# A change to a kernel

A Trainium2 kernel in raw Bass. Each change is traced through the code before it is run; then its result is given, and at the end why.

## The inputs

From the reference program:

~~~python
kernel_name = 'mk_xattn_ffn_d1_seqx_r8_db92a5'
~~~

The reference program's inputs, by name, type and shape:

~~~text
x: float32 [8, 128, 512]
ctx_4096: float32 [8, 128, 512]
L0_xattn_Wq: float32 [512, 4096]
L0_xattn_Wk: float32 [512, 512]
L0_xattn_Wv: float32 [512, 512]
L0_xattn_Wo: float32 [4096, 512]
L0_ffn_weight: float32 [512, 512]
L0_ffn_bias: float32 [512]
L0_ffn_gate_w: float32 [8, 512]
L0_ffn_in_channel_scale: float32 [8, 512]
L0_ffn_out_channel_scale: float32 [8, 512]
~~~

## The kernel

This version passes the check below. Parts that the changes do not touch are left out, as marked.

~~~python
import concourse.bass as bass
from concourse import mybir
from contextlib import ExitStack
HI, LO = 0, 1
TERMS = ((HI, HI), (HI, LO), (LO, HI))
def xattn_ffn(nc, x, ctx, wq, wk, wv, wo, ffn_w, ffn_b, gate_w, in_cs, out_cs, out):
    fp32 = mybir.dt.float32
    f32r = mybir.dt.float32r
    ALU = mybir.AluOpType
    ACT = mybir.ActivationFunctionType
    AX = mybir.AxisListType
    P = 128
    B, T, D = x.shape
    HC = D // P
    HEADS = wq.shape[1] // P
    G = wk.shape[1] // P
    QH = 4
    QUADS = HEADS // G // QH
    KEYS = 2 * T
    KC = KEYS // P
    E = gate_w.shape[0]
    HALF = 4
    NHALF = B // HALF
    UNITS = NHALF * QH
    PRE_UNITS = 2 * B + 2 * G * NHALF
    SCALE = float(P) ** -0.5
    EPS = 1e-5
    OS = 4
    LEAD = 3
    NB = KEYS // 32
    QB = P // 32
    es = ExitStack()
    with es:
        def sb(stack, name, shape, dt=fp32):
            return stack.enter_context(nc.sbuf_tensor(name, shape, dt))
        def sem(name):
            return es.enter_context(nc.semaphore(name))
        k_park = nc.dram_tensor("k_park", (G, P, B, 2, KEYS), fp32).ap()
        v_park = nc.dram_tensor("v_park", (G, P, B, 2, KC, P), fp32).ap()
        p_park = nc.dram_tensor("p_park", (4, QB, P, KC * QH * 32), fp32).ap()
        r_park = nc.dram_tensor("r_park", (4, P * QH), fp32).ap()
        xT = sb(es, "xT", [P, 2, HC, B * T], f32r)
        acc = sb(es, "acc", [P, B, D])
        wq_pair = sb(es, "wq_pair", [P, 2, HC, QH * P], f32r)
        raw_a = sb(es, "raw_a", [P, HC, D])
        raw_b = sb(es, "raw_b", [P, QH, D])
        ident = sb(es, "ident", [P, P])
# ... lines 48 to 54 left out
        rstd = sb(es, "rstd", [P, 2 * B])
        neg_half = sb(es, "neg_half", [P, 1])
        gate_raw = sb(es, "gate_raw", [P, D])
        scales = sb(es, "scales", [P, 2, D], f32r)
        nmax = sb(es, "nmax", [P, 2, 2])
        esum = sb(es, "esum", [P, 2, QH])
        rsum = sb(es, "rsum", [P, 2, QH])
        bias_b = sb(es, "bias_b", [P, D])
        gateT = sb(es, "gateT", [P, HC, E])
        with ExitStack() as pre:
            wv_pair = sb(pre, "wv_pair", [P, 2, HC, D], f32r)
            craw = sb(pre, "craw", [P, B, D])
            cT = sb(pre, "cT", [P, 2, HC, B * T], f32r)
# ... lines 68 to 70 left out
        with ExitStack() as att:
            kg = sb(att, "kg", [P, B, 2, KEYS], f32r)
            vg = sb(att, "vg", [P, B, 2, KC, P], f32r)
            qT = sb(att, "qT", [P, 2, QH, B * T], f32r)
            wo_pair = sb(att, "wo_pair", [P, 2, QH, D], f32r)
            prob = sb(att, "prob", [P, 2, 2, KEYS])
            p_turned = sb(att, "p_turned", [P, 2, NB, QH, 32])
            p_high = sb(att, "p_high", [P, QB, KC, QH * 32], f32r)
            r_all = sb(att, "r_all", [P, 2, P, QH])
            p_low = sb(att, "p_low", [P, 2, QB, KC, QH * 32], f32r)
            oT = sb(att, "oT", [P, 2, QH, T], f32r)
            gmin = sb(att, "gmin", [P, 1])
            gbias = sb(att, "gbias", [P, 1])
            gfac = sb(att, "gfac", [P, B])
            gexp = sb(att, "gexp", [P, E])
            gsum = sb(att, "gsum", [P, 1])
            grec = sb(att, "grec", [P, 1])
            route3 = sb(att, "route3", [P, P])
            routeT = sb(att, "routeT", [P, T], f32r)
        with ExitStack() as fin:
            yT = sb(fin, "yT", [P, 2, HC, T])
            oscale = sb(fin, "oscale", [P, OS, D])
        sgnT = wq_pair[:, HI]
        z_pair = wq_pair[:, LO].rearrange("p (n s) (c t) -> p n s c t", n=2, c=HC)
        bank = [es.enter_context(nc.psum_tensor(f"bank{i}", [P, 512], fp32)) for i in range(8)]
        s_bank, t_bank, proj_bank = bank[0:2], bank[2:4], bank[6:8]
        av_bank, wo_bank = bank[4], bank[5]
        router_bank = t_bank * (B // 2)
        oscale_bank = [proj_bank[0]] * B
        prod_bank = [proj_bank[1]] * (B - 3) + [wo_bank, s_bank[0]]
        last_prod = [s_bank[1], av_bank]
        x_in = [sem(f"x_in{b}") for b in range(B)]
        c_in = [sem(f"c_in{b}") for b in range(B)]
        wv_in = [sem(f"wv_in{c}") for c in range(HC)]
        wk_in, wq_in, wo_in, gate_in, bias_in, scales_in = (
# ... lines 106 to 112 left out
        zeroed, const_ready = sem("zeroed"), sem("const_ready")
# ... lines 114 to 121 left out
        proj_ready, proj_hi, proj_lo = sem("proj_ready"), sem("proj_hi"), sem("proj_lo")
        first_hi, first_lo = sem("first_hi"), sem("first_lo")
        s_ready, max_ready, exp_ready, turned, p_parked, p_in, r_parked, r_in = (
            [sem(f"{n}{p}") for p in range(2)]
            for n in ("s_ready", "max_ready", "exp_ready", "turned", "p_parked", "p_in", "r_parked",
                      "r_in"))
        rsum_ready, o_scaled = sem("rsum_ready"), sem("o_scaled")
        p_hi, p_lo, av_ready, o_hi, o_lo, wo_ready, wo_free, acc_ready = (
            sem(n) for n in ("p_hi", "p_lo", "av_ready", "o_hi", "o_lo", "wo_ready", "wo_free",
                             "acc_ready"))
        sgn_step, sgn_ready, sgnt_ready, sgnt_copied, gatet_ready, gatet_copied = (
            sem(n) for n in ("sgn_step", "sgn_ready", "sgnt_ready", "sgnt_copied", "gatet_ready",
                             "gatet_copied"))
        yt_ready, yt_copied, logit_ready, gmin_ready, gbias_ready, gexp_ready, route_ready = (
            sem(n) for n in ("yt_ready", "yt_copied", "logit_ready", "gmin_ready", "gbias_ready",
                             "gexp_ready", "route_ready"))
        gsum_ready, grec_ready, gfac_ready = (sem(n) for n in ("gsum_ready", "grec_ready", "gfac_ready"))
# ... lines 139 to 147 left out
        def count(g, per_quad, qd, k):
            return g * (QUADS * per_quad) + (per_quad * qd + k)
        def quad_after(g, qd, k):
            return (g, qd + k) if qd + k < QUADS else (g + 1, qd + k - QUADS)
        def step_after(g, qd, t, k):
            return (g, qd, t + k) if t + k < B else (*quad_after(g, qd, 1), t + k - B)
        def pairs(g, qd, t):
            return g * (QUADS * B // 2) + (B // 2 * qd + t // 2 + 1)
        def head_cols(h):
            return slice(h * P, (h + 1) * P)
        def steps(g, qd, k):
            return g * (QUADS * B) + (B * qd + k + 1)
        def open_loop(engine, *semaphores):
            for s in semaphores:
                engine.sem_inc(s, 1)
        @block.sync
        def _(sp):
            wq_v = wq.rearrange("(c p) n -> p c n", p=P)
            wo_v = wo.rearrange("(h p) n -> p h n", p=P)
            def words(pair):
                return pair.bitcast(fp32)
            def load_x(b):
                sp.dma_start(acc[:, b, :], x[b]).then_inc(x_in[b], 16)
            def load_c(b):
                sp.dma_start(craw[:, b, :], ctx[b]).then_inc(c_in[b], 16)
            def load_wq(g, quad, c):
                cols = bass.ds(g * (QUADS * QH * P) + quad * QH * P, QH * P)
                sp.dma_start(raw_a[:, c, :], wq_v[:, c, cols]).then_inc(wq_in, 16)
            def load_wo(g, quad, h):
                head = bass.ds(g * (QUADS * QH) + quad * QH + h, 1)
                sp.dma_start(raw_b[:, h, :], wo_v[:, head, :].rearrange("p a n -> p (a n)")
                             ).then_inc(wo_in, 16)
            def load_k(g, b):
                sp.dma_start(words(kg[:, b, :, :]), k_park[g, :, b, :, :]).then_inc(k_in[b], 16)
            def load_v(g, b):
                sp.dma_start(words(vg[:, b, :, :, :]), v_park[g, :, b, :, :, :]).then_inc(v_in[b], 16)
# ... lines 184 to 239 left out
            def park_p(g, qd, t):
                for p in range(2):
                    sp.wait_ge(turned[p], steps(g, qd, t + 1))
                sp.dma_start(p_park[t % 4].rearrange("i (r j) e -> (i r) (j e)", j=QB),
                             p_turned[:, t % 2].rearrange("p k h q -> p (k h q)")
                             ).then_inc(p_parked[t % 2], 16)
                sp.wait_ge(rsum_ready, steps(g, qd, t + 1))
                sp.dma_start(r_park[t % 4].rearrange("(q h) -> q h", h=QH), rsum[:, t % 2]
                             ).then_inc(r_parked[t % 2], 16)
            def fetch_p(g, qd, t, first=False):
                sp.wait_ge(p_parked[t % 2], 16 * pairs(g, qd, t))
                if not first:
                    sp.wait_ge(av_ready, steps(g, qd, t - 1))
                sp.dma_start(words(p_low[:, t % 2]).rearrange("p i c q -> p i (c q)"),
                             p_park[t % 4].rearrange("i p e -> p i e")).then_inc(p_in[t % 2], 16)
            def fetch_r(g, qd, t, first=False):
                sp.wait_ge(r_parked[t % 2], 16 * pairs(g, qd, t))
                if not first:
                    sp.wait_ge(o_scaled, steps(g, qd, t - 2))
                sp.dma_start(r_all[:, t % 2].rearrange("p q h -> p (q h)"),
                             r_park[t % 4].rearrange("(a n) -> a n", a=1).broadcast_to((P, P * QH))
                             ).then_inc(r_in[t % 2], 16)
            park_p(0, 0, 0)
            fetch_p(0, 0, 0, first=True)
            fetch_r(0, 0, 0, first=True)
            park_p(0, 0, 1)
            fetch_p(0, 0, 1, first=True)
            def step(g, qd, t, last):
                final = last and qd == QUADS - 1
                first = g == 0 and qd == 0 and t == 0
                if not first and not (final and t + 1 >= B):
                    fetch_p(*step_after(g, qd, t, 1))
                if not (final and t + LEAD - 1 >= B):
                    park_p(*step_after(g, qd, t, LEAD - 1))
                if not (final and t + 1 >= B):
                    fetch_r(*step_after(g, qd, t, 1), first)
                if not final:
                    for h in {1: (0, 1), 5: (2,), 6: (3,)}.get(t, ()):
                        sp.wait_ge(wo_lo, count(g, QH, qd, QH))
                        load_wo(*quad_after(g, qd, 1), h)
                    ng, nqd = quad_after(g, qd, 1)
                    for c in {2: (0, 1), 3: (2,), 4: (3,)}.get(t, ()):
                        sp.wait_ge(wq_lo, count(ng, QH, nqd, QH))
                        if last:
                            sp.dma_start(raw_a[:, c, :], ffn_w[c * P:(c + 1) * P, :]).then_inc(ffn_in[c], 16)
                        else:
                            load_wq(*quad_after(g, qd, 2), c)
                if qd == QUADS - 1 and not last:
                    for p in range(2):
                        sp.wait_ge(s_ready[p], steps(g, qd, t + 1))
                    sp.wait_ge(av_ready, steps(g, qd, t + 1))
                    load_k(g + 1, t)
                    load_v(g + 1, t)
            def group(g, last):
                for qd in range(QUADS):
                    for t in range(B):
                        step(g, qd, t, last)
# ... lines 297 to 306 left out
        @block.gpsimd
        def _(pool):
            open_loop(pool, p_lo)
            pool.memset(ident[:, :], 0.0).then_inc(zeroed, 1)
            pool.memset(neg_half[:, :], -0.5).then_inc(const_ready, 1)
            pool.memset(scales[:, :, :].bitcast(fp32), 0.0).then_inc(zeroed, 1)
            pool.wait_ge(zeroed, 1)
            pool.affine_select(out=ident[:, :], in_=ident[:, :], compare_op=ALU.not_equal, fill=1.0,
                               base=0, pattern=[[-1, P]], channel_multiplier=1
                               ).then_inc(const_ready, 1)
            def split_lo(pair, raw, c, hi_sem, hi_count, lo_sem):
                pool.wait_ge(hi_sem, hi_count)
                nc.gpsimd.tensor_tensor(pair[:, LO, c, :], raw[:, c, :], pair[:, HI, c, :],
                                        ALU.subtract).then_inc(lo_sem, 1)
            def make_rstd(i):
                sign = 1.0 if i < B else -1.0
                col = slice(i, i + 1)
                pool.wait_ge(mv_ready, i + 1)
                nc.gpsimd.tensor_scalar(vare[:, col], mv[:, i, 1:2], EPS, None, ALU.add
                                        ).then_inc(rstd_step, 1)
                pool.wait_ge(rstd_step, 3 * i + 1)
                nc.gpsimd.tensor_tensor(rstd0[:, col], vare[:, col], neg_half[:, :], ALU.pow
                                        ).then_inc(rstd_step, 1)
                pool.wait_ge(rstd_step, 3 * i + 2)
                nc.gpsimd.tensor_scalar(nwt[:, col], rstd0[:, col], rstd0[:, col], vare[:, col],
                                        ALU.mult, ALU.mult).then_inc(rstd_step, 1)
                pool.wait_ge(rstd_step, 3 * i + 3)
                nc.gpsimd.tensor_scalar(nwt3[:, col], nwt[:, col], -0.5 * sign, 1.5 * sign, ALU.mult,
                                        ALU.add).then_inc(rstd_ready, 1)
                pool.wait_ge(rstd_ready, 2 * i + 1)
                nc.gpsimd.tensor_tensor(rstd[:, col], rstd0[:, col], nwt3[:, col], ALU.mult
                                        ).then_inc(rstd_ready, 1)
            pool.wait_ge(const_ready, 2)
            for b in range(B):
                make_rstd(b)
# ... lines 342 to 345 left out
            def bias_add(b):
                pool.wait_ge(y_ready, B + b + 1)
                nc.gpsimd.tensor_tensor(acc[:, b], acc[:, b], bias_b[:, :], ALU.add
                                        ).then_inc(bias_added, 1)
            def ffn_add(b):
                pool.wait_ge(scaled_ready, b + 1)
                pool.wait_ge(bias_added, b + 1)
                nc.gpsimd.tensor_tensor(acc[:, b], acc[:, b], oscale[:, b % OS], ALU.add
                                        ).then_inc(out_ready, 1)
            def p_rest(g, qd, t):
                pool.wait_ge(p_hi, steps(g, qd, t + 1))
                part = p_low[:, t % 2].rearrange("p i c q -> p (i c q)")
                nc.gpsimd.tensor_tensor(part, part.bitcast(fp32),
                                        p_high[:, :].rearrange("p i c q -> p (i c q)"),
                                        ALU.subtract).then_inc(p_lo, 1)
            def wq_rest(g, qd, h):
                cols = head_cols(h)
                pool.wait_ge(wq_hi, count(g, QH, qd, h + 1))
                nc.gpsimd.tensor_tensor(wq_pair[:, LO, :, cols], raw_a[:, :, cols],
                                        wq_pair[:, HI, :, cols], ALU.subtract).then_inc(wq_lo, 1)
            def wo_rest(g, qd, h):
                pool.wait_ge(wo_hi, count(g, QH, qd, h + 1))
                nc.gpsimd.tensor_tensor(wo_pair[:, LO, h, :], raw_b[:, h, :], wo_pair[:, HI, h, :],
                                        ALU.subtract).then_inc(wo_lo, 1)
# ... lines 370 to 383 left out
            def step(g, qd, t, last):
                if t == 0:
                    for h in range(QH):
                        wo_rest(g, qd, h)
                p_rest(*step_after(g, qd, t, 1))
                if t >= B - 3 and not last:
                    wq_rest(*quad_after(g, qd, 2), t - (B - 3))
                if t == 1 and not (last and qd == QUADS - 1):
                    wq_rest(*quad_after(g, qd, 1), 3)
                if last and qd == QUADS - 2 and 3 <= t < 3 + HC:
                    sgn(t - 3)
            def final_step(t):
                g, qd = G - 1, QUADS - 1
                if t + 1 < B:
                    p_rest(g, qd, t + 1)
                make_rstd(B + t - 1)
                if t >= 2:
                    bias_add(t - 2)
                if t >= 4:
                    ffn_add(t - 4)
            def group(g, last):
                for qd in range(QUADS):
                    for t in range(B):
                        if last and qd == QUADS - 1 and t > 0:
                            final_step(t)
                        else:
                            step(g, qd, t, last)
# ... lines 411 to 428 left out
        def _(act):
            open_loop(act, *exp_ready, p_hi, o_hi)
            def copy(dst, src):
                return nc.scalar.activation(dst, src, ACT.Copy)
            def split_hi(pair, raw, c, sem_):
                copy(pair[:, HI, c, :], raw[:, c, :]).then_inc(sem_, 1)
            def xt_half(b):
                act.wait_ge(xt_ready, b + 1)
                copy(xT[:, HI, :, b * T:(b + 1) * T],
                     t_bank[0][:, :].rearrange("p (c t) -> p c t", c=HC)).then_inc(xt_hi, 1)
            def ct_half(b):
                act.wait_ge(ct_ready, b + 1)
                copy(cT[:, HI, :, b * T:(b + 1) * T],
                     t_bank[1][:, :].rearrange("p (c t) -> p c t", c=HC)).then_inc(ct_hi, 1)
# ... lines 443 to 500 left out
            def exps(g, qd, t, p, first=False):
                act.wait_ge(max_ready[p], steps(g, qd, t + 1))
                act.wait_ge(turned[p], steps(g, qd, t))
                if not first:
                    act.wait_ge(rsum_ready, steps(g, qd, t - 1))
                for j in range(2):
                    h = 2 * p + j
                    ins = nc.scalar.activation(prob[:, p, j], s_bank[p][:, j * KEYS:(j + 1) * KEYS],
                                               ACT.Exp, bias=nmax[:, p, j:j + 1],
                                               accum_out=esum[:, t % 2, h:h + 1])
                ins.then_inc(exp_ready[p], 1)
            def p_half(g, qd, t, first=False):
                act.wait_ge(p_in[t % 2], 16 * pairs(g, qd, t))
                if not first:
                    act.wait_ge(av_ready, steps(g, qd, t))
                    act.wait_ge(p_lo, steps(g, qd, t))
                copy(p_high[:, :].rearrange("p i c q -> p (i c q)"),
                     p_low[:, t % 2].bitcast(fp32).rearrange("p i c q -> p (i c q)")).then_inc(p_hi, 1)
            def wq_half(g, qd, h):
                cols = head_cols(h)
                if h == 0:
                    act.wait_ge(wq_in, 16 * count(g, HC, qd, HC))
                act.wait_ge(proj_ready, count(g, UNITS, qd, PRE_UNITS + QH + h + 1 - UNITS))
                copy(wq_pair[:, HI, :, cols], raw_a[:, :, cols]).then_inc(wq_hi, 1)
# ... lines 525 to 532 left out
            def o_half(g, qd, t):
                act.wait_ge(o_scaled, steps(g, qd, t))
                act.wait_ge(wo_ready, steps(g, qd, t))
                copy(oT[:, HI].rearrange("p h (i q) -> p h i q", i=QB),
                     av_bank[:, :].rearrange("p (i h q) -> p h i q", i=QB, h=QH)).then_inc(o_hi, 1)
            def sgn_copy(c):
                act.wait_ge(sgnt_ready, c + 1)
                copy(sgnT[:, c, :], proj_bank[c % 2][:, :]).then_inc(sgnt_copied, 1)
            def routet_copy(b):
                act.wait_ge(routet_ready, b + 1)
                act.wait_ge(oscale_ready, b)
                copy(routeT[:, :], router_bank[b][:, 0:T]).then_inc(routet_copied, 1)
            def oscale_copy(b):
                act.wait_ge(oscale_ready, b + 1)
                if b >= OS:
                    act.wait_ge(out_ready, b - OS + 1)
                act.wait_ge(gfac_ready, b + 1)
                nc.scalar.activation(oscale[:, b % OS], oscale_bank[b][:, :], ACT.Copy,
                                     scale=gfac[:, b:b + 1]).then_inc(oscale_copied, 1)
            def z_half(b):
                act.wait_ge(z_ready, b + 1)
                if b >= 2:
                    act.wait_ge(ffn_ready, b - 1)
                copy(z_pair[:, b % 2, HI], router_bank[b][:, :].rearrange("p (c t) -> p c t", c=HC)
                     ).then_inc(z_hi, 1)
            def yt_copy(b):
                act.wait_ge(yt_ready, b + 1)
                if b >= 2:
                    act.wait_ge(z_ready, b - 1)
                    act.wait_ge(logit_ready, b - 1)
                copy(yT[:, b % 2], router_bank[b][:, :].rearrange("p (c t) -> p c t", c=HC)
                     ).then_inc(yt_copied, 1)
            def gate_exp(b):
                act.wait_ge(gbias_ready, b + 1)
                if b >= 1:
                    act.wait_ge(gsum_ready, b)
                nc.scalar.activation(gexp[:, :], router_bank[b][:, 0:E], ACT.Exp, bias=gbias[:, :],
                                     scale=rstd[:, B + b:B + b + 1]).then_inc(gexp_ready, 1)
            def step(g, qd, t, last):
                final, ahead = last and qd == QUADS - 1, step_after(g, qd, t, LEAD)
                if t == 0:
                    wo_half(g, qd, 0)
                    wo_half(g, qd, 1)
                    wo_half(g, qd, 2)
                o_half(g, qd, t)
                if t == 0:
                    wo_half(g, qd, 3)
                exps(*ahead, 0)
                p_half(*step_after(g, qd, t, 1))
                if t >= B - 3 and not last:
                    wq_half(*quad_after(g, qd, 2), t - (B - 3))
                if t == 1 and not final:
                    wq_half(*quad_after(g, qd, 1), 3)
                if not final:
                    q_half(*quad_after(g, qd, 1), t)
                exps(*ahead, 1)
                if final:
                    sgn_copy(0)
                    sgn_copy(1)
            def ffn_norm(b):
                i = B + b
                if b == 0:
                    act.wait_ge(sgn_ready, HC)
                elif b >= 2:
                    act.wait_ge(yt_ready, b - 1)
                act.wait_ge(mv_ready, i + 1)
                nc.scalar.activation(y[:, i % 2], acc[:, b, :], ACT.Identity, bias=mv[:, i, 0:1],
                                     scale=-1.0).then_inc(y_ready, 1)
            def final_step(t):
                g, qd = G - 1, QUADS - 1
                if t >= 3:
                    z_half(t - 3)
                    oscale_copy(t - 3)
                ffn_norm(t - 1)
                o_half(g, qd, t)
                if t >= 2:
                    gate_exp(t - 2)
                if t + 1 < B:
                    p_half(g, qd, t + 1)
                if t + LEAD < B:
                    exps(g, qd, t + LEAD, 0)
                if t == 1:
                    sgn_copy(2)
                    sgn_copy(3)
                if t + LEAD < B:
                    exps(g, qd, t + LEAD, 1)
                if t >= 2:
                    routet_copy(t - 2)
                yt_copy(t - 1)
            def group(g, last):
                for qd in range(QUADS):
                    for t in range(B):
                        if last and qd == QUADS - 1 and t > 0:
                            final_step(t)
                        else:
                            step(g, qd, t, last)
# ... lines 629 to 652 left out
            routet_copy(B - 1)
            oscale_copy(B - 2)
            z_half(B - 1)
            oscale_copy(B - 1)
        @block.vector
        def _(dve):
            open_loop(dve, *max_ready, rsum_ready, *turned, o_lo, acc_ready)
            def subtract(dst, a, b):
                return nc.vector.tensor_tensor(dst, a, b, ALU.subtract)
            def layer_stats(i, b):
                nc.vector.bn_stats(stats[:, i % 2], acc[:, b, :]).then_inc(stats_ready, 1)
                dve.wait_ge(stats_ready, i + 1)
                nc.vector.bn_aggr(mv[:, i], stats[:, i % 2]).then_inc(mv_ready, 1)
            def layer_norm(i, b):
                dve.wait_ge(rstd_ready, 2 * i + 2)
                nc.vector.tensor_scalar(y[:, i % 2], acc[:, b, :], mv[:, i, 0:1], rstd[:, i:i + 1],
                                        ALU.subtract, ALU.mult).then_inc(y_ready, 1)
            def xt_rest(b):
                dve.wait_ge(xt_hi, b + 1)
                part = xT[:, :, :, b * T:(b + 1) * T]
                subtract(part[:, LO], t_bank[0][:, :].rearrange("p (c t) -> p c t", c=HC),
                         part[:, HI]).then_inc(xt_lo, 1)
            def ct_rest(b):
                dve.wait_ge(ct_hi, b + 1)
                part = cT[:, :, :, b * T:(b + 1) * T]
                subtract(part[:, LO], t_bank[1][:, :].rearrange("p (c t) -> p c t", c=HC),
                         part[:, HI]).then_inc(ct_lo, 1)
# ... lines 680 to 707 left out
            for u in range(G * NHALF):
                if u == 6:
                    dve.wait_ge(scales_hi, 3)
                    subtract(scales[32:32 + E], y[32:32 + E], scales[32:32 + E]).then_inc(scales_ready, 1)
                for kc in range(KC):
                    n = 2 * B + 2 * u + kc
# ... lines 714 to 717 left out
            def q_rest(g, qd, u, first=False):
                half, h = divmod(u, QH)
                done = 0
                if first and u == QH - 1:
                    done = T
                    dve.wait_ge(first_hi, 1)
                    nc.vector.scalar_tensor_tensor(qT[:, LO, h, 0:T], proj_bank[u % 2][:, 0:T], SCALE,
                                                   qT[:, HI, h, 0:T], ALU.mult, ALU.subtract
                                                   ).then_inc(first_lo, 1)
                dve.wait_ge(proj_hi, count(g, UNITS, qd, PRE_UNITS + u + 1))
                cols = slice(half * 512 + done, (half + 1) * 512)
                nc.vector.scalar_tensor_tensor(qT[:, LO, h, cols], proj_bank[u % 2][:, done:512], SCALE,
                                               qT[:, HI, h, cols], ALU.mult, ALU.subtract
                                               ).then_inc(proj_lo, 1)
            def row_max(g, qd, t, p):
                dve.wait_ge(s_ready[p], steps(g, qd, t + 1))
                nc.vector.tensor_reduce(nmax[:, p], s_bank[p][:, :].rearrange(
                    "p (h k) -> p h k", h=2), AX.X, ALU.max, negate=True).then_inc(max_ready[p], 1)
            def row_recip(g, qd, t, first=False):
                for p in range(2):
                    dve.wait_ge(exp_ready[p], steps(g, qd, t + 1))
                if not first:
                    dve.wait_ge(r_parked[t % 2], 16 * pairs(g, qd, t) - 16)
                nc.vector.reciprocal(rsum[:, t % 2], esum[:, t % 2]).then_inc(rsum_ready, 1)
            def turn(g, qd, t, p, first=False):
                dve.wait_ge(exp_ready[p], steps(g, qd, t + 1))
                if not first:
                    dve.wait_ge(p_parked[t % 2], 16 * pairs(g, qd, t) - 16)
                nc.vector.transpose(
                    p_turned[:, t % 2, :, 2 * p:2 * p + 2, :].rearrange("p k h q -> p h k q"),
                    prob[:, p].rearrange("p h (k e) -> p h k e", e=32)).then_inc(turned[p], 1)
            def accumulate(g, qd, t):
                dve.wait_ge(wo_ready, steps(g, qd, t + 1))
                nc.vector.tensor_tensor(acc[:, t], wo_bank[:, :], acc[:, t], ALU.add
                                        ).then_inc(acc_ready, 1)
            def o_scale(g, qd, t):
                dve.wait_ge(av_ready, steps(g, qd, t + 1))
                dve.wait_ge(r_in[t % 2], 16 * pairs(g, qd, t))
                o = av_bank[:, :].rearrange("p (i h q) -> p i h q", i=QB, h=QH)
                nc.vector.tensor_tensor(o, o, r_all[:, t % 2].rearrange("p (i q) h -> p i h q", i=QB),
                                        ALU.mult).then_inc(o_scaled, 1)
            def o_rest(g, qd, t):
                dve.wait_ge(o_hi, steps(g, qd, t + 1))
                subtract(oT[:, LO].rearrange("p h (i q) -> p h i q", i=QB),
                         av_bank[:, :].rearrange("p (i h q) -> p h i q", i=QB, h=QH),
                         oT[:, HI].rearrange("p h (i q) -> p h i q", i=QB)).then_inc(o_lo, 1)
            def ffn_stats(b):
                dve.wait_ge(acc_ready, steps(G - 1, QUADS - 1, b + 1))
                layer_stats(B + b, b)
            def z_make(b):
                dve.wait_ge(iscale_ready, b + 1)
                nc.vector.tensor_tensor(router_bank[b][:, :], router_bank[b][:, :],
                                        yT[:, b % 2].rearrange("p c t -> p (c t)"), ALU.mult
                                        ).then_inc(z_ready, 1)
            def z_rest(b):
                dve.wait_ge(z_hi, b + 1)
                subtract(z_pair[:, b % 2, LO],
                         router_bank[b][:, :].rearrange("p (c t) -> p c t", c=HC),
                         z_pair[:, b % 2, HI]).then_inc(z_lo, 1)
            def gate_max(b):
                dve.wait_ge(logit_ready, b + 1)
                nc.vector.tensor_reduce(gmin[:, :], router_bank[b][:, 0:E], AX.X, ALU.min
                                        ).then_inc(gmin_ready, 1)
                dve.wait_ge(gmin_ready, b + 1)
                dve.wait_ge(rstd_ready, 2 * (B + b) + 2)
                if b >= 1:
                    dve.wait_ge(gexp_ready, b)
                nc.vector.tensor_scalar(gbias[:, :], gmin[:, :], rstd[:, B + b:B + b + 1], -1.0, ALU.mult,
                                        ALU.mult).then_inc(gbias_ready, 1)
            def gate_route(b):
                dve.wait_ge(gexp_ready, b + 1)
                if b >= 1:
                    dve.wait_ge(routet_ready, b)
                blocks = route3[:, :].bitcast(f32r).rearrange("p (r e) -> p r e", r=4)
                nc.vector.tensor_scalar(blocks[:, 0:2, 0:E],
                                        gexp[:, :].unsqueeze(1).to_broadcast([P, 2, E]),
                                        1.0, None, ALU.mult).then_inc(route_hi, 1)
                dve.wait_ge(route_hi, b + 1)
                subtract(blocks[:, 2, 0:E], gexp[:, :], blocks[:, 0, 0:E]).then_inc(route_ready, 1)
            def gate_factor(b):
                nc.vector.tensor_reduce(gsum[:, :], gexp[:, :], AX.X, ALU.add).then_inc(gsum_ready, 1)
                dve.wait_ge(gsum_ready, b + 1)
                nc.vector.reciprocal(grec[:, :], gsum[:, :]).then_inc(grec_ready, 1)
                dve.wait_ge(grec_ready, b + 1)
                nc.vector.tensor_scalar(gfac[:, b:b + 1], grec[:, :], grec[:, :],
                                        rstd[:, B + b:B + b + 1], ALU.mult, ALU.mult
                                        ).then_inc(gfac_ready, 1)
            def ffn_scale(b):
                dve.wait_ge(ffn_ready, b + 1)
                dve.wait_ge(oscale_copied, b + 1)
                nc.vector.tensor_tensor(oscale[:, b % OS], prod_bank[b][:, :], oscale[:, b % OS], ALU.mult
                                        ).then_inc(scaled_ready, 1)
# ... lines 810 to 820 left out
            def step(g, qd, t, last):
                final, ahead = last and qd == QUADS - 1, step_after(g, qd, t, LEAD)
                o_scale(g, qd, t)
                row_max(*ahead, 0)
                o_rest(g, qd, t)
                turn(*ahead, 0)
                row_max(*ahead, 1)
                if not final:
                    q_rest(*quad_after(g, qd, 1), t)
                turn(*ahead, 1)
                row_recip(*ahead)
                if not final:
                    accumulate(g, qd, t)
            def final_step(t):
                g, qd = G - 1, QUADS - 1
                accumulate(g, qd, t - 1)
                if t >= 3:
                    z_make(t - 3)
                if t > 1:
                    ffn_stats(t - 1)
                o_scale(g, qd, t)
                if t == 1:
                    ffn_stats(t - 1)
                if t >= 2:
                    gate_max(t - 2)
                if t >= 3:
                    z_rest(t - 3)
                o_rest(g, qd, t)
                if t + LEAD < B:
                    row_max(g, qd, t + LEAD, 0)
                if t >= 2:
                    gate_route(t - 2)
                if t + LEAD < B:
                    row_max(g, qd, t + LEAD, 1)
                    turn(g, qd, t + LEAD, 0)
                if t >= 2:
                    gate_factor(t - 2)
                if 3 <= t < B - 1:
                    ffn_scale(t - 3)
                if t + LEAD < B:
                    turn(g, qd, t + LEAD, 1)
                    row_recip(g, qd, t + LEAD)
            def group(g, last):
                for qd in range(QUADS):
                    if last and qd == QUADS - 1:
                        dve.wait_ge(route3_zeroed, 1)
                    for t in range(B):
                        if last and qd == QUADS - 1 and t > 0:
                            final_step(t)
                        else:
                            step(g, qd, t, last)
            for u in range(QH):
                q_rest(0, 0, u, first=True)
            for t in range(LEAD):
                row_max(0, 0, t, 0)
                row_max(0, 0, t, 1)
                turn(0, 0, t, 0, first=t < 2)
                turn(0, 0, t, 1, first=t < 2)
# ... lines 879 to 904 left out
        def _(pe):
# ... lines 906 to 919 left out
            def xt_transpose(b):
                pe.wait_ge(y_ready, b + 1)
                pe.wait_ge(xt_lo, b)
                for c in range(HC):
                    last = nc.tensor.transpose(t_bank[0][:, c * T:(c + 1) * T],
                                               y[:, b % 2, c * P:(c + 1) * P], ident[:, :])
                last.then_inc(xt_ready, 1)
# ... lines 927 to 996 left out
            def attend(g, qd, t):
                if qd == 0:
                    pe.wait_ge(v_in[t], 16 * (g + 1))
                pe.wait_ge(o_lo, steps(g, qd, t))
                n = 0
                pe.wait_ge(p_hi, steps(g, qd, t + 1))
                for vs, ps in ((HI, p_high), (LO, p_high), (HI, p_low[:, t % 2])):
                    if n == 2 * KC:
                        pe.wait_ge(p_lo, steps(g, qd, t + 1))
                    for kc in range(KC):
                        last = nc.tensor.matmul(av_bank[:, :], vg[:, t, vs, kc, :], ps[:, :, kc, :],
                                                start=(n == 0), stop=(n == 3 * KC - 1))
                        n += 1
                last.then_inc(av_ready, 1)
# ... lines 1011 to 1037 left out
            def y_transpose(b):
                pe.wait_ge(y_ready, B + b + 1)
                if b >= 2:
                    pe.wait_ge(z_lo, b - 1)
                for c in range(HC):
                    last = nc.tensor.transpose(router_bank[b][:, c * T:(c + 1) * T],
                                               y[:, b % 2, c * P:(c + 1) * P], ident[:, :])
                last.then_inc(yt_ready, 1)
            def logits(b):
                pe.wait_ge(yt_copied, b + 1)
                for c in range(HC):
                    last = nc.tensor.matmul(router_bank[b][:, 0:E], yT[:, b % 2, c, :],
                                            gateT[:, c, :], start=(c == 0), stop=(c == HC - 1))
                last.then_inc(logit_ready, 1)
            def route_transpose(b):
                pe.wait_ge(route_ready, b + 1)
                nc.tensor.transpose(router_bank[b][:, 0:T], route3[:, :], ident[:, :]
                                    ).then_inc(routet_ready, 1)
            def channel_scales(b):
# ... lines 1057 to 1066 left out
                nc.tensor.matmul(oscale_bank[b][:, :], routeT[:, :], scales[:, 1, :], start=True,
                                 stop=True).then_inc(oscale_ready, 1)
            def ffn_product(b, parts=(HI, LO)):
                for s in parts:
                    if s == LO:
                        pe.wait_ge(z_lo, b + 1)
                    else:
                        if b == 0:
                            pe.wait_ge(sgnt_copied, HC)
                        elif b < B - 3:
                            pe.wait_ge(scaled_ready, b)
                        elif b == B - 3:
                            pe.wait_ge(acc_ready, steps(G - 1, QUADS - 1, B))
                        else:
                            pe.wait_ge(exp_ready[0], steps(G - 1, QUADS - 1, B))
                        pe.wait_ge(z_hi, b + 1)
                    for c in range(HC):
                        last = nc.tensor.matmul(prod_bank[b][:, :], z_pair[:, b % 2, s, c, :],
                                                sgnT[:, c, :], start=(s == HI and c == 0),
                                                stop=(s == LO and c == HC - 1))
                    if s == LO:
                        last.then_inc(ffn_ready, 1)
# ... lines 1089 to 1101 left out
            def step(g, qd, t, last):
                final, ahead = last and qd == QUADS - 1, step_after(g, qd, t, LEAD)
                attend(g, qd, t)
                scores(*ahead, 0)
                if not final:
                    q_unit(*quad_after(g, qd, 1), t)
                scores(*ahead, 1)
                if final:
                    sgn_transpose(0)
                    sgn_transpose(1)
                project_out(g, qd, t, (0, 1, 2, 3))
            def final_step(t):
                g, qd = G - 1, QUADS - 1
                attend(g, qd, t)
                if LEAD <= t < B - 1 and t + LEAD >= B:
                    ffn_product(t - 3, (HI,))
                if t >= 2:
                    logits(t - 2)
                if t + LEAD < B:
                    scores(g, qd, t + LEAD, 0)
                    scores(g, qd, t + LEAD, 1)
                if t == 1:
                    sgn_transpose(2)
                    sgn_transpose(3)
                if LEAD <= t < B - 1:
                    ffn_product(t - 3, (HI, LO) if t + LEAD < B else (LO,))
                project_out(g, qd, t, (0, 1))
                if t >= 2:
                    route_transpose(t - 2)
                y_transpose(t - 1)
                project_out(g, qd, t, (2, 3))
                if t >= 2:
                    channel_scales(t - 2)
            def group(g, last):
                for qd in range(QUADS):
                    for t in range(B):
                        if last and qd == QUADS - 1 and t > 0:
                            final_step(t)
                        else:
                            step(g, qd, t, last)
# ... lines 1142 to 1148 left out
            pe.wait_ge(gatet_copied, 1)
            for g in range(G - 1):
                group(g, False)
            pe.wait_ge(scales_ready, 1)
            group(G - 1, True)
            logits(B - 2)
            ffn_product(B - 4)
            y_transpose(B - 1)
            route_transpose(B - 2)
            ffn_product(B - 3, (HI,))
            logits(B - 1)
            channel_scales(B - 2)
            ffn_product(B - 3, (LO,))
# ... lines 1162 to 1166 left out
_INS = ["x", "ctx_4096", "L0_xattn_Wq", "L0_xattn_Wk", "L0_xattn_Wv", "L0_xattn_Wo", "L0_ffn_weight",
        "L0_ffn_bias", "L0_ffn_gate_w", "L0_ffn_in_channel_scale", "L0_ffn_out_channel_scale"]
def kernel(**inputs):
# ... lines 1170 to 1174 left out
    for name in _INS:
        a = np.ascontiguousarray(inputs[name])
        arrays[f"in_{name}"] = a
        args.append(nc.dram_tensor(f"in_{name}", a.shape, mybir.dt.from_np(a.dtype),
                                   kind="ExternalInput").ap())
    args.append(nc.dram_tensor("out_y", arrays["in_x"].shape, mybir.dt.float32,
# ... lines 1181 to 1185 left out
~~~

## The check

Each version is built for the chip and then run in the instruction-level simulator with its race detector on. The run must end, and the outputs must be finite and agree with the reference within bounds. A version can fail by a data race, a semaphore race, a deadlock, NaN or inf, wrong values, a read of memory that it has not written, or a refusal by the build. The simulator fills memory that was never written with NaN and refuses most reads of bytes that still belong to an earlier tile.

## Change 1, to the kernel above

~~~diff
--- before.py
+++ after.py
@@ -38,7 +38,7 @@
         k_park = nc.dram_tensor("k_park", (G, P, B, 2, KEYS), fp32).ap()
         v_park = nc.dram_tensor("v_park", (G, P, B, 2, KC, P), fp32).ap()
         p_park = nc.dram_tensor("p_park", (4, QB, P, KC * QH * 32), fp32).ap()
-        r_park = nc.dram_tensor("r_park", (4, P * QH), fp32).ap()
+        r_park = nc.dram_tensor("r_park", (4, QB, QH, 32), fp32).ap()
         xT = sb(es, "xT", [P, 2, HC, B * T], f32r)
         acc = sb(es, "acc", [P, B, D])
         wq_pair = sb(es, "wq_pair", [P, 2, HC, QH * P], f32r)
@@ -58,7 +58,8 @@
         scales = sb(es, "scales", [P, 2, D], f32r)
         nmax = sb(es, "nmax", [P, 2, 2])
         esum = sb(es, "esum", [P, 2, QH])
-        rsum = sb(es, "rsum", [P, 2, QH])
+        rsum = sb(es, "rsum", [P, 2, 32])
+        r_turned = sb(es, "r_turned", [P, 2, 32])
         bias_b = sb(es, "bias_b", [P, D])
         gateT = sb(es, "gateT", [P, HC, E])
         with ExitStack() as pre:
@@ -76,13 +77,11 @@
             prob = sb(att, "prob", [P, 2, 2, KEYS])
             p_turned = sb(att, "p_turned", [P, 2, NB, QH, 32])
             p_high = sb(att, "p_high", [P, QB, KC, QH * 32], f32r)
-            r_all = sb(att, "r_all", [P, 2, P, QH])
+            r_all = sb(att, "r_all", [P, 2, P * QH])
             p_low = sb(att, "p_low", [P, 2, QB, KC, QH * 32], f32r)
             oT = sb(att, "oT", [P, 2, QH, T], f32r)
-            gmin = sb(att, "gmin", [P, 1])
             gbias = sb(att, "gbias", [P, 1])
             gfac = sb(att, "gfac", [P, B])
-            gexp = sb(att, "gexp", [P, E])
             gsum = sb(att, "gsum", [P, 1])
             grec = sb(att, "grec", [P, 1])
             route3 = sb(att, "route3", [P, P])
@@ -96,6 +95,8 @@
         s_bank, t_bank, proj_bank = bank[0:2], bank[2:4], bank[6:8]
         av_bank, wo_bank = bank[4], bank[5]
         router_bank = t_bank * (B // 2)
+        gmin = [bank_[:, 2 * P:2 * P + 1] for bank_ in router_bank]
+        gexp = [bank_[:, 3 * P:3 * P + E] for bank_ in router_bank]
         oscale_bank = [proj_bank[0]] * B
         prod_bank = [proj_bank[1]] * (B - 3) + [wo_bank, s_bank[0]]
         last_prod = [s_bank[1], av_bank]
@@ -125,7 +126,7 @@
             [sem(f"{n}{p}") for p in range(2)]
             for n in ("s_ready", "max_ready", "exp_ready", "turned", "p_parked", "p_in", "r_parked",
                       "r_in"))
-        rsum_ready, o_scaled = sem("rsum_ready"), sem("o_scaled")
+        rsum_ready, r_ready, o_scaled = sem("rsum_ready"), sem("r_ready"), sem("o_scaled")
         p_hi, p_lo, av_ready, o_hi, o_lo, wo_ready, wo_free, acc_ready = (
             sem(n) for n in ("p_hi", "p_lo", "av_ready", "o_hi", "o_lo", "wo_ready", "wo_free",
                              "acc_ready"))
@@ -243,9 +244,10 @@
                 sp.dma_start(p_park[t % 4].rearrange("i (r j) e -> (i r) (j e)", j=QB),
                              p_turned[:, t % 2].rearrange("p k h q -> p (k h q)")
                              ).then_inc(p_parked[t % 2], 16)
-                sp.wait_ge(rsum_ready, steps(g, qd, t + 1))
-                sp.dma_start(r_park[t % 4].rearrange("(q h) -> q h", h=QH), rsum[:, t % 2]
-                             ).then_inc(r_parked[t % 2], 16)
+                sp.wait_ge(r_ready, steps(g, qd, t + 1))
+                for i in range(QB):
+                    sp.dma_start(r_park[t % 4, i], r_turned[32 * i:32 * i + QH, t % 2]
+                                 ).then_inc(r_parked[t % 2], 16)
             def fetch_p(g, qd, t, first=False):
                 sp.wait_ge(p_parked[t % 2], 16 * pairs(g, qd, t))
                 if not first:
@@ -253,11 +255,11 @@
                 sp.dma_start(words(p_low[:, t % 2]).rearrange("p i c q -> p i (c q)"),
                              p_park[t % 4].rearrange("i p e -> p i e")).then_inc(p_in[t % 2], 16)
             def fetch_r(g, qd, t, first=False):
-                sp.wait_ge(r_parked[t % 2], 16 * pairs(g, qd, t))
+                sp.wait_ge(r_parked[t % 2], 16 * QB * pairs(g, qd, t))
                 if not first:
                     sp.wait_ge(o_scaled, steps(g, qd, t - 2))
-                sp.dma_start(r_all[:, t % 2].rearrange("p q h -> p (q h)"),
-                             r_park[t % 4].rearrange("(a n) -> a n", a=1).broadcast_to((P, P * QH))
+                sp.dma_start(r_all[:, t % 2],
+                             r_park[t % 4].rearrange("(a i) h q -> a (i h q)", a=1).broadcast_to((P, P * QH))
                              ).then_inc(r_in[t % 2], 16)
             park_p(0, 0, 0)
             fetch_p(0, 0, 0, first=True)
@@ -310,6 +312,7 @@
             pool.memset(ident[:, :], 0.0).then_inc(zeroed, 1)
             pool.memset(neg_half[:, :], -0.5).then_inc(const_ready, 1)
             pool.memset(scales[:, :, :].bitcast(fp32), 0.0).then_inc(zeroed, 1)
+            pool.memset(rsum[:, :, :], 0.0).then_inc(zeroed, 1)
             pool.wait_ge(zeroed, 1)
             pool.affine_select(out=ident[:, :], in_=ident[:, :], compare_op=ALU.not_equal, fill=1.0,
                                base=0, pattern=[[-1, P]], channel_multiplier=1
@@ -564,9 +567,7 @@
                      ).then_inc(yt_copied, 1)
             def gate_exp(b):
                 act.wait_ge(gbias_ready, b + 1)
-                if b >= 1:
-                    act.wait_ge(gsum_ready, b)
-                nc.scalar.activation(gexp[:, :], router_bank[b][:, 0:E], ACT.Exp, bias=gbias[:, :],
+                nc.scalar.activation(gexp[b], router_bank[b][:, 0:E], ACT.Exp, bias=gbias[:, :],
                                      scale=rstd[:, B + b:B + b + 1]).then_inc(gexp_ready, 1)
             def step(g, qd, t, last):
                 final, ahead = last and qd == QUADS - 1, step_after(g, qd, t, LEAD)
@@ -607,10 +608,10 @@
                 o_half(g, qd, t)
                 if t >= 2:
                     gate_exp(t - 2)
+                if t + LEAD < B:
+                    exps(g, qd, t + LEAD, 0)
                 if t + 1 < B:
                     p_half(g, qd, t + 1)
-                if t + LEAD < B:
-                    exps(g, qd, t + LEAD, 0)
                 if t == 1:
                     sgn_copy(2)
                     sgn_copy(3)
@@ -656,7 +657,7 @@
             oscale_copy(B - 1)
         @block.vector
         def _(dve):
-            open_loop(dve, *max_ready, rsum_ready, *turned, o_lo, acc_ready)
+            open_loop(dve, *max_ready, rsum_ready, r_ready, *turned, o_lo, acc_ready)
             def subtract(dst, a, b):
                 return nc.vector.tensor_tensor(dst, a, b, ALU.subtract)
             def layer_stats(i, b):
@@ -736,9 +737,11 @@
             def row_recip(g, qd, t, first=False):
                 for p in range(2):
                     dve.wait_ge(exp_ready[p], steps(g, qd, t + 1))
+                nc.vector.reciprocal(rsum[:, t % 2, 0:QH], esum[:, t % 2]).then_inc(rsum_ready, 1)
+                dve.wait_ge(rsum_ready, steps(g, qd, t + 1))
                 if not first:
-                    dve.wait_ge(r_parked[t % 2], 16 * pairs(g, qd, t) - 16)
-                nc.vector.reciprocal(rsum[:, t % 2], esum[:, t % 2]).then_inc(rsum_ready, 1)
+                    dve.wait_ge(r_parked[t % 2], 16 * QB * (pairs(g, qd, t) - 1))
+                nc.vector.transpose(r_turned[:, t % 2], rsum[:, t % 2]).then_inc(r_ready, 1)
             def turn(g, qd, t, p, first=False):
                 dve.wait_ge(exp_ready[p], steps(g, qd, t + 1))
                 if not first:
@@ -753,9 +756,8 @@
             def o_scale(g, qd, t):
                 dve.wait_ge(av_ready, steps(g, qd, t + 1))
                 dve.wait_ge(r_in[t % 2], 16 * pairs(g, qd, t))
-                o = av_bank[:, :].rearrange("p (i h q) -> p i h q", i=QB, h=QH)
-                nc.vector.tensor_tensor(o, o, r_all[:, t % 2].rearrange("p (i q) h -> p i h q", i=QB),
-                                        ALU.mult).then_inc(o_scaled, 1)
+                nc.vector.tensor_tensor(av_bank[:, :], av_bank[:, :], r_all[:, t % 2], ALU.mult
+                                        ).then_inc(o_scaled, 1)
             def o_rest(g, qd, t):
                 dve.wait_ge(o_hi, steps(g, qd, t + 1))
                 subtract(oT[:, LO].rearrange("p h (i q) -> p h i q", i=QB),
@@ -776,13 +778,13 @@
                          z_pair[:, b % 2, HI]).then_inc(z_lo, 1)
             def gate_max(b):
                 dve.wait_ge(logit_ready, b + 1)
-                nc.vector.tensor_reduce(gmin[:, :], router_bank[b][:, 0:E], AX.X, ALU.min
+                nc.vector.tensor_reduce(gmin[b], router_bank[b][:, 0:E], AX.X, ALU.min
                                         ).then_inc(gmin_ready, 1)
                 dve.wait_ge(gmin_ready, b + 1)
                 dve.wait_ge(rstd_ready, 2 * (B + b) + 2)
                 if b >= 1:
                     dve.wait_ge(gexp_ready, b)
-                nc.vector.tensor_scalar(gbias[:, :], gmin[:, :], rstd[:, B + b:B + b + 1], -1.0, ALU.mult,
+                nc.vector.tensor_scalar(gbias[:, :], gmin[b], rstd[:, B + b:B + b + 1], -1.0, ALU.mult,
                                         ALU.mult).then_inc(gbias_ready, 1)
             def gate_route(b):
                 dve.wait_ge(gexp_ready, b + 1)
@@ -790,12 +792,12 @@
                     dve.wait_ge(routet_ready, b)
                 blocks = route3[:, :].bitcast(f32r).rearrange("p (r e) -> p r e", r=4)
                 nc.vector.tensor_scalar(blocks[:, 0:2, 0:E],
-                                        gexp[:, :].unsqueeze(1).to_broadcast([P, 2, E]),
+                                        gexp[b].unsqueeze(1).to_broadcast([P, 2, E]),
                                         1.0, None, ALU.mult).then_inc(route_hi, 1)
+                nc.vector.tensor_reduce(gsum[:, :], gexp[b], AX.X, ALU.add).then_inc(gsum_ready, 1)
                 dve.wait_ge(route_hi, b + 1)
-                subtract(blocks[:, 2, 0:E], gexp[:, :], blocks[:, 0, 0:E]).then_inc(route_ready, 1)
+                subtract(blocks[:, 2, 0:E], gexp[b], blocks[:, 0, 0:E]).then_inc(route_ready, 1)
             def gate_factor(b):
-                nc.vector.tensor_reduce(gsum[:, :], gexp[:, :], AX.X, ALU.add).then_inc(gsum_ready, 1)
                 dve.wait_ge(gsum_ready, b + 1)
                 nc.vector.reciprocal(grec[:, :], gsum[:, :]).then_inc(grec_ready, 1)
                 dve.wait_ge(grec_ready, b + 1)
@@ -833,19 +835,28 @@
                     accumulate(g, qd, t)
             def final_step(t):
                 g, qd = G - 1, QUADS - 1
-                accumulate(g, qd, t - 1)
-                if t >= 3:
+                if t + LEAD < B:
+                    accumulate(g, qd, t - 1)
+                    if t >= 3:
+                        z_make(t - 3)
+                    if t > 1:
+                        ffn_stats(t - 1)
+                    o_scale(g, qd, t)
+                    if t == 1:
+                        ffn_stats(t - 1)
+                    else:
+                        gate_max(t - 2)
+                    if t >= 3:
+                        z_rest(t - 3)
+                    o_rest(g, qd, t)
+                else:
                     z_make(t - 3)
-                if t > 1:
+                    accumulate(g, qd, t - 1)
+                    o_scale(g, qd, t)
+                    z_rest(t - 3)
+                    o_rest(g, qd, t)
+                    gate_max(t - 2)
                     ffn_stats(t - 1)
-                o_scale(g, qd, t)
-                if t == 1:
-                    ffn_stats(t - 1)
-                if t >= 2:
-                    gate_max(t - 2)
-                if t >= 3:
-                    z_rest(t - 3)
-                o_rest(g, qd, t)
                 if t + LEAD < B:
                     row_max(g, qd, t + LEAD, 0)
                 if t >= 2:
@@ -869,6 +880,7 @@
                             final_step(t)
                         else:
                             step(g, qd, t, last)
+            dve.wait_ge(zeroed, 3)
             for u in range(QH):
                 q_rest(0, 0, u, first=True)
             for t in range(LEAD):
@@ -1113,7 +1125,7 @@
             def final_step(t):
                 g, qd = G - 1, QUADS - 1
                 attend(g, qd, t)
-                if LEAD <= t < B - 1 and t + LEAD >= B:
+                if t + LEAD >= B:
                     ffn_product(t - 3, (HI,))
                 if t >= 2:
                     logits(t - 2)
@@ -1152,7 +1164,7 @@
             pe.wait_ge(scales_ready, 1)
             group(G - 1, True)
             logits(B - 2)
-            ffn_product(B - 4)
+            ffn_product(B - 4, (LO,))
             y_transpose(B - 1)
             route_transpose(B - 2)
             ffn_product(B - 3, (HI,))
~~~

### Trace

1. The diff in order.
 - `r_park` becomes (4, QB, QH, 32). `rsum` grows to [P, 2, 32], and `r_turned` [P, 2, 32] is new. `r_all` is flat. SBUF `gmin` and `gexp` go.
 - `gmin[b]` and `gexp[b]` become columns 256 and 384.. of `router_bank[b]` (PSUM banks 2 and 3).
 - Semaphore `r_ready` is new. `park_p` issues QB DMAs on `r_parked`, and `fetch_r` waits for 16 * QB * pairs.
 - Pool adds a memset of `rsum` on `zeroed`.
 - `gate_exp` loses its `gsum_ready` wait. ACT `final_step` puts `exps(...,0)` before `p_half`.
 - DVE: `open_loop` gains `r_ready`; `row_recip` is reciprocal plus transpose; `o_scale` is flat; `gate_*` use PSUM operands; the gsum reduce moves into `gate_route`; `final_step` splits on `t + LEAD < B`; `dve.wait_ge(zeroed, 3)` is added.
 - PE: `ffn_product(t - 3, (HI,))` now also runs at t = B-1, and the tail does only LO for B-4.

2. Shapes. UNITS = NHALF * 4, and `q_unit` is driven once for each t, so B = 8. By the printed shape of `x`, T = 128, HC = 4 and D = 512, and HC*T fills a bank. QB = 4 and LEAD = 3, and with B = 8 `final_step` runs for t = 1..7 in the final group's last quad.

3. Does the reciprocal layout match the consumer? The 32x32 block transpose gives r_turned[32i+h, q] = rsum[32i+q, h]. The DMA takes `r_turned[32 * i:32 * i + QH, t % 2]`, which is [4, 32], into `r_park[t % 4, i]`. The broadcast is then (i h q), the order in which `o_rest` reads `av_bank` ("p (i h q)"). `o_scale` has one PSUM tensor input, as VectorE requires. The layout is right.

4. Are columns 4..31 of `rsum` written before the transpose reads them? `pool.memset(rsum[:, :, :], 0.0).then_inc(zeroed, 1)` is the third increment of `zeroed`, and `dve.wait_ge(zeroed, 3)` precedes the first `row_recip`. Pool's `wait_ge(zeroed, 1)` still names the first memset. Settled by that DVE wait.

5. Counts. For t=0, `r_ready` goes 1 to 2 and SP waits for steps(0,0,1) = 2. Four DMAs bring `r_parked[0]` to 64, and `fetch_r` waits 64*1. For t=2 the transpose waits 64*(2-1) = 64, so `r_turned[:, 0]` has been drained before it is overwritten. No increments of pair 2 can start before that, because their park waits for `r_ready`. A middle trip, t=4, waits 128. The removed wait before the reciprocal guarded the DMA's read of `rsum`, whose reader is now the DVE transpose. The DVE wait for `rsum_ready` at t-1 finishes the reciprocal that sits behind transpose t-2 in a strict FIFO. No race there.

6. SBUF. The printed large tensors plus `y` come to about 210,560 bytes with E = 8. The small ones, including the grown `rsum` and `r_turned`, add about 1,100, giving about 211,660 against about 208 KiB. The tensors in lines 48 to 54 are inferred from their uses. The sum fits, with little left.

7. Gate values in PSUM. `gate_max` writes `gmin[b]` after `logit_ready`, ACT writes `gexp[b]` after `gbias_ready`, and DVE reads it after `gexp_ready`. PE next touches the bank in `route_transpose(b)`, after `route_ready`, which the last `gexp` read increments; the reduce into gsum stands ahead of that subtract in the FIFO. Engines alternate on the bank. The dropped `gsum_ready` wait guarded one shared `gexp`. Now b and b+1 lie in different banks, and b+2 comes after `y_transpose(b + 2)`, which waits for `z_lo`. Each VectorE operation has one PSUM tensor input. `channel_scales` is partly left out; it follows `route_transpose` in PE order.

8. ACT reorder: can `exps(t+3, 0)` ahead of `p_half(t+1)` block? It needs `row_max(t+3, 0)`, which follows `o_rest(t)`, which needs `o_half(t)`, already earlier on ACT. The scores precede `project_out` in PE's `final_step(t)`. For t = 1..4 the printed lines show no cycle; `scores` is left out.

9. DVE reorder for t >= 5. The new sequence is `z_make(t-3)`, `accumulate(t-1)`, `o_scale(t)`, `z_rest(t-3)`, `o_rest(t)`, `gate_max(t-2)`, `ffn_stats(t-1)`. Before, `ffn_stats(t-1)` stood ahead of `o_scale(t)` for t > 1. Who waits for `ffn_stats`? ACT's `ffn_norm(t - 1)` has `act.wait_ge(mv_ready, i + 1)` with i = B + t - 1. ACT's `final_step` order is unchanged here: `z_half(t-3)`, `oscale_copy(t-3)`, `ffn_norm(t - 1)`, then `o_half(g, qd, t)`.

10. Trip t = 5 by hand.
 - DVE: `z_make(2)`, `accumulate(4)` and `o_scale(5)` can proceed, and `z_rest(2)` can once ACT's `z_half(2)` has run. `o_rest(5)` then waits for `o_hi` at steps(g, qd, 6).
 - That value needs `o_half(5)` on ACT; `o_half` is the only printed incrementer besides the opening one.
 - ACT: `z_half(2)`, `oscale_copy(2)`, then `ffn_norm(4)` with i = 12 waits for `mv_ready` >= 13. Stats so far: i = 0..7 for the first norm, and 8..11 from `ffn_stats(0..3)`, called at t = 1..4. The count is 12.
 - Increment 13 comes from `ffn_stats(4)`, which stands after `o_rest(5)` in DVE's program.
 So DVE waits for ACT's `o_half(5)`, which stands behind `ffn_norm(4)`, which waits for DVE's `ffn_stats(4)`. Both streams run in program order, so the cycle never opens.

11. Could t <= 4 meet the same cycle? At t = 1 `ffn_stats(0)` is after `o_scale(1)` but before `o_rest(1)`, and at t = 2..4 it comes before `o_scale`. Those trips pass, so t = 5 is the first.

12. PE at t = 7: `ffn_product(4, (HI,))` waits for `scaled_ready` >= 4, from `ffn_scale(3)` at DVE t = 6, and `z_hi` >= 5, from `z_half(4)` at the head of ACT t = 7, fed by `z_make(4)`. This would be consistent, and the tail's LO completes the group. The run never reaches it.

13. Weighing. The reciprocal path, the PSUM gate values and the counts close on printed lines. The ordering cycle at t = 5 needs no particular timing and rests on printed lines, but for the first norm's eight additions to `mv_ready`. The forecast is that the run stops in the final quad, with DVE at `o_hi` and ACT at `mv_ready`, before any output is complete.

Verdict before the run: it deadlocks (chance of passing: 3 in 100).

### Result

The version deadlocked.

~~~text
DeadlockException: Deadlock detected!
simulate(): machine quiescent with 15 timeline(s) still parked — deadlock:
  Core 0: ACT waits for DVE, DVE waits for ACT.
  Core 0: ACT is stuck at I-3395 (Activation, kernel.py:600): mv_ready (Sem165) is 12 and must be >= 13. DVE I-5338 (BNStatsAggregate, kernel.py:666) would add 1, but comes 5 instructions after I-5328, where DVE is stuck; 3 more instructions would add to it.
~~~

## Trying a fix

Step 10 found it: at `t = 5` ACT needs `mv_ready` 13, has 12, and DVE's addition follows its stop. The ACT order must put `o_half` ahead of `ffn_norm`, so `o_rest` can pass; swapping there keeps the new DVE order, where the alternative undoes its late `ffn_stats`.

~~~diff
--- before.py
+++ after.py
@@ -605,6 +605,6 @@
                     z_half(t - 3)
                     oscale_copy(t - 3)
+                o_half(g, qd, t)
                 ffn_norm(t - 1)
-                o_half(g, qd, t)
                 if t >= 2:
                     gate_exp(t - 2)
~~~

`o_half(t)` needs only `o_scaled` and the previous `wo_ready`, neither of which waits for `ffn_norm(t - 1)`. DVE can then pass `o_rest(t)`, finish `gate_max(t - 2)` and reach `ffn_stats(t - 1)` before ACT needs it. No count or storage changes. The risk is a second fault in the left-out tails, or in the early HI product at `t = 7`, which the first run never reached; the printed waits there close. Chance of passing: 88 in 100.

The patched version passed the check.

The pass confirms the order at t = 5 to 7, in the simulator; it was not run on a chip. The swap cures the fault. It also covers t = 1 to 4, where no cycle stood, and gives up `ffn_norm` ahead of `o_half`'s waits. "reach `ffn_stats(t - 1)` before ACT needs it" is false: ACT may get there first and wait. That `wo_ready` is free of `ffn_norm` rests partly on left-out `project_out`.

## Why change 1 failed

The rule is that each engine's stream runs in program order, so no wait may need work that stands behind it through another engine. In the passing kernel `ffn_stats(t - 1)` stood before `o_rest(t)` in each `final_step` trip, so it never depended on that trip's `o_half`. The Trainium skill's "TensorE: Matmul & The Clock Gate" calls ACT and DVE strict FIFO, so a chip would hang too (not run).

The trace in hindsight. The forecast was right, by the right cause; steps 9 and 10 decided it.

Step 2 is false in its reasoning: "`q_unit` is driven once for each t, so B = 8". UNITS is B // 4 * 4, which equals B for any multiple of four, so this fixes nothing. B = 8 itself fits the message: 12 is 8 + 4, and 3 more remain.

Step 6 inferred unseen tensors; the run started, so the space doubt is settled. Step 8 lacked `scores` and step 7 part of `channel_scales`. Step 13's "before any output is complete" is too strong: `ffn_scale(0)` stands in DVE's t = 3 trip and `ffn_add(0)` in Pool's t = 4 trip, so by the printed lines `acc[:, 0]` can be final before the stall at t = 5; only the whole output is certain to be incomplete. The patched version's pass shows no fault in the reciprocal path or the PSUM gate values under the simulator.

To carry over. When a change moves a producing step later on one engine, list what now stands ahead of it and check, in every trip that takes the new order, whether any of that needs, directly or through further engines, work that is issued only after a wait for the moved step.
